# A change to a kernel

A Trainium2 kernel in raw Bass. Each change is traced through the code before it is run; then its result is given, and at the end why.

## The inputs

From the reference program:

~~~python
kernel_name = 'mk_gnn_ffn_d2_gnn_r32_5b02e3'
~~~

The reference program's inputs, by name, type and shape:

~~~text
x: float32 [96, 1024]
src: int32 [3072]
dst: int32 [3072]
edge_type_5: int32 [3072]
L0_gnn_edge_type_weights: float32 [4]
L0_gnn_wq: float32 [1024, 1024]
L0_gnn_bq: float32 [1024]
L0_gnn_wk: float32 [1024, 1024]
L0_gnn_bk: float32 [1024]
L0_gnn_wv: float32 [1024, 1024]
L0_gnn_bv: float32 [1024]
L0_gnn_wiq: float32 [1024, 1024]
L0_gnn_biq: float32 [1024]
L0_gnn_wik: float32 [1024, 1024]
L0_gnn_bik: float32 [1024]
L0_gnn_wiv: float32 [1024, 1024]
L0_gnn_biv: float32 [1024]
L0_gnn_wo: float32 [1024, 1024]
L0_gnn_bo: float32 [1024]
L0_ffn_centroid: float32 [8, 1024]
L0_ffn_Wg: float32 [8, 1024, 2736]
L0_ffn_bg: float32 [8, 2736]
L0_ffn_W1: float32 [8, 1024, 2736]
L0_ffn_b1: float32 [8, 2736]
L0_ffn_W2: float32 [8, 2736, 1024]
L0_ffn_b2: float32 [8, 1024]
L1_gnn_W: float32 [1024, 1024]
L1_gnn_b: float32 [1024]
L1_ffn_rhs: float32 [1024, 1024]
~~~

## The kernel

This version passes the check below. Parts that the changes do not touch are left out, as marked.

~~~python
import numpy as np
import concourse.bass as bass
from concourse import mybir
from contextlib import ExitStack
def gnn_moe_gcn_int8_kernel(nc, x_in, src_in, dst_in, etype_in, etw_in,
                            wq, bq, wk, bk, wv, bv, wiq, biq, wik, bik, wiv, biv, wo, bo,
                            centroid, Wg, bg, W1, b1, W2, b2, gcn_w, gcn_b, rhs_in, out):
    F32, BF16, I32 = mybir.dt.float32, mybir.dt.bfloat16, mybir.dt.int32
    ALU, ACT, AX = mybir.AluOpType, mybir.ActivationFunctionType, mybir.AxisListType
    P = 128
    N, D = x_in.shape
    KD = D // P
    HALF = D // 2
    HC = HALF // P
    NE, _, FF = Wg.shape
    FC = -(-FF // P)
    CW = [min(P, FF - P * c) for c in range(FC)]
    EDGES = src_in.shape[0]
    EC = EDGES // P
    DH = 64
    HEADS = D // DH
    NTYPES = etw_in.shape[0]
    LN_EPS, NEG, INT8_MAX = 1e-5, -1e30, 127.0
    RMAX = bass.bass_isa.ReduceOp.max
# ... lines 25 to 32 stand in the diff
        return sum(CW[c] for c in GROUPS[g])
    LAST_STEP = NG * NE - 1
    def first_unit(t):
        return 0 if isinstance(t, int) and t == 0 else 6 * t - 2
    SQUARES = [wq, wiq, wk, wik, wv, wiv, wo, gcn_w]
    LQ, LIQ, LK, LIK, LV, LIV, LO, LG = range(8)
    HALVES = 2 * len(SQUARES)
    HSLOTS = 4
    WT2_SLOT, EARLY_SLOT = 4, 6
    LOAD_ORDER = [LQ, LIQ, LK, LIK, LV, LIV, LG, LO]
    SECOND = (LIQ, LIK, LIV, LO)
    LAST = {s: max(range(s, HALVES, HSLOTS)) for s in range(HSLOTS)}
    QUADRANT_OUT = (LQ, LK, LV)
    Q, B = 4, 32
    QF = D // Q
    TGROUPS = []
    def add_groups(name, n, first=0):
        for k in range(n):
            TGROUPS.append(((name, k), first if first == "a" else "va"[(first + k) % 2]))
    add_groups("x0", 2)
    add_groups("cols", 1, "a")
    add_groups("edges", 1, "a")
    for hf in range(2):
        add_groups(("w", LO, hf), KD, "a")
    add_groups("probs", 4)
    add_groups("x1", 2)
    add_groups("we", 1)
    add_groups("q", 2)
    TINDEX = {name: i for i, (name, _) in enumerate(TGROUPS)}
    TB = 4
# ... lines 63 to 68 left out
    C_CEN = C_B1 + NE * FC
    NCOLS = C_CEN + KD * NE
    ctx = ExitStack()
    with ctx:
        def sb(name, shape, dt=F32):
# ... lines 74 to 76 left out
        ring_at = -(-nc.sbuf_base // 32) * 32
        ring = sb("ring", [P, SLOTS, SLOT])
# ... lines 79 to 81 left out
        aT = sb("aT", [P, KD, N])
        cols = sb("cols", [P, NCOLS])
        we_b = sb("we_b", [P, NE, N])
        ident = sb("ident", [P, P])
# ... lines 86 to 93 left out
        sc = sb("sc", [N, 8])
        at = {"arena": 0, "ring": 0}
        places = {"arena": arena[:, :], "ring": ring[:, EARLY_SLOT:SLOTS, :].rearrange("p s n -> p (s n)")}
        def carve(rows, n, dt=F32, place="arena"):
# ... lines 98 to 106 left out
        ln = carve(N, D)
        b2_sb = carve(NE, D)
# ... lines 109 to 114 left out
        v2 = carve(N, D)
        outT = linT
        end = at["arena"]
        S = chunked(carve(N, HEADS * N, place="ring"), N)
# ... lines 119 to 124 left out
        e_int = chunked(carve(EC, 3 * P, I32, "ring"), P)
        eT = chunked(carve(P, 4 * EC, place="ring"), EC)
        at["arena"], at["ring"] = start, 0
        bg_rows = chunked(carve(FC, NE * P), P)
        b1_rows = chunked(carve(FC, NE * P), P)
        vec_rows = carve(C_BG, P)
        sq = carve(NE, D)
        cen = carve(NE, D, place="ring")
        at["arena"] = max(end, at["arena"])
# ... lines 134 to 142 left out
        mx = chunked(carve(N, 3 * HEADS), HEADS)
        dist = chunked(carve(N, 8 * NE), NE)
        cmp = carve(N, 3 * NE * NE).rearrange("p (a e f) -> p a e f", e=NE, f=NE)
        weT = carve(NE, N)
        csq = carve(NE, 2)
        at["arena"] = 0
        rhs_q = chunked(carve(P, KD * D, BF16), D)
        rblk = chunked(carve(P, KD * P), P)
        rscale = carve(P, D)
# ... lines 152 to 166 stand in the diff
        h_lo = expert_buffer("h_lo", [HC, N], F32R)
        gate_row = expert_buffer("gate_row", [HALF], F32)
# ... lines 169 to 175 stand in the diff
        qf = ring[0:N, 4, 0:D]
        qb = ring[0:N, 4, D:D + D // 2].bitcast(BF16)
        qT = chunked(ring[:, 4, 2 * D:2 * D + KD * N // 2].bitcast(BF16), N)
        res = ring[0:N, 5, 0:D]
        bank = [ctx.enter_context(nc.psum_tensor(f"bank{i}", [P, HALF], F32)) for i in range(8)]
        tbank, obank, sbank = bank[0:4], bank[4:6], bank[6:8]
        gate_bank, up_bank, gateT_bank, upT_bank = tbank
        acc_bank = obank
        s_const = sem("s_const")
# ... lines 185 to 189 left out
        s_gcnb = sem("s_gcnb")
        s_rblk = sem("s_rblk")
        s_wt = sem("s_wt")
        s_full = [sem(f"s_full{s}") for s in range(SLOTS)]
        s_t = sem("s_t")
        s_tv = sem("s_tv")
        s_ta = sem("s_ta")
        s_o = sem("s_o")
        s_od = sem("s_od")
        s_s = sem("s_s")
# ... lines 200 to 205 left out
        s_ln = sem("s_ln")
# ... lines 207 to 216 left out
        s_csq = sem("s_csq")
        s_xsq = sem("s_xsq")
        s_gd = sem("s_gd")
        s_ga = sem("s_ga")
        s_we = sem("s_we")
        s_init = sem("s_init")
        s_split_x = sem("s_split_x")
        s_hi = sem("s_hi")
        s_lo = sem("s_lo")
        s_unit = sem("s_unit")
# ... lines 227 to 231 left out
        s_hh = sem("s_hh")
# ... lines 233 to 238 left out
        s_rq = sem("s_rq")
# ... lines 240 to 244 left out
        S_KEY, S_ADJ, S_CODE, S_SC, S_PV, S_DIST, S_WE, S_Z, S_ROW = 0, 6, 7, 13, 17, 19, 20, 22, 24
        O_GCN, O_INT8 = 2 * LG, 2 * LG + 2
        ROW_LOADS = 16 * (len(VECTORS) + 5)
        def half_index(m, hf):
            return 2 * LOAD_ORDER.index(m) + hf
        def half_loads(i):
            return 1 if LOAD_ORDER[i // 2] == LO else Q
        def half_loaded(i):
            return 16 * sum(half_loads(j) for j in range(i % HSLOTS, i + 1, HSLOTS))
        def wait_taken(eng, name):
            who, n = taken(TINDEX[name])
            eng.wait_ge(s_tv if who == "v" else s_ta, n)
# ... lines 257 to 262 stand in the diff
                n = kind if t == 0 else 2 + 3 * (t - 1) + kind
                return (n if t <= LAST_STEP else 3 * t - 1) % RAW
            return (2 + kind) % RAW
        def raw_loads(e, s, kind):
            t = NG * e + s
            if isinstance(t, int) and t == 0:
                n = 1
            elif isinstance(t, int) and t > LAST_STEP:
                n = LAST_STEP + 2
            elif kind == GATE:
                n = t
            elif kind == UP:
                n = t + 1
            else:
# ... lines 277 to 302 stand in the diff
        @block.sync
        def _(sp):
            def half_freed(i):
                m, hf = LOAD_ORDER[i // 2], i % 2
                if m != LO:
                    sp.wait_ge(s_wt, i + 1)
                else:
                    sp.wait_ge(s_t, TINDEX[(("w", m, hf), KD - 1)] + 1)
            def small_loads():
                for k, (v, t) in enumerate(((src_in, 0), (dst_in, 1), (etype_in, 2))):
                    sp.dma_start(e_int[:, t, :], v.rearrange("(c j) -> c j", j=P)).then_inc(s_edges, 16)
                sp.wait_ge(s_rows0, 2)
                for i, v in enumerate(VECTORS):
                    rows = vec_rows[i * KD:(i + 1) * KD, :]
                    if i in QUADRANT_OUT:
                        sp.dma_start(rows.rearrange("k (q b) -> k q b", b=B), v.rearrange("(q k b) -> k q b", q=Q, b=B)
                                      ).then_inc(s_rows, 16)
                    else:
                        sp.dma_start(rows, v.rearrange("(k j) -> k j", j=P)).then_inc(s_rows, 16)
                for rows, v in ((bg_rows, bg), (b1_rows, b1)):
                    sp.dma_start(rows[0:FC - 1, :, :], v[:, 0:(FC - 1) * P].rearrange("e (c j) -> c e j", j=P)
                                  ).then_inc(s_rows, 16)
                    sp.dma_start(rows[FC - 1:FC, :, 0:CW[-1]], v[:, (FC - 1) * P:FF].rearrange("e (c j) -> c e j", c=1)
                                  ).then_inc(s_rows, 16)
                sp.dma_start(cen, centroid).then_inc(s_rows, 16)
                sp.dma_start(etw, etw_in.partition_broadcast(N)).then_inc(s_small, 16)
                sp.dma_start(b2_sb, b2).then_inc(s_small, 16)
                sp.dma_start(bo_row, bo.partition_broadcast(1)).then_inc(s_small, 16)
            sp.dma_start(x[:, :], x_in).then_inc(s_x, 16)
            for i in range(HALVES):
                m, hf, s = LOAD_ORDER[i // 2], i % 2, i % HSLOTS
                if i >= HSLOTS:
                    half_freed(i - HSLOTS)
                if i == 2:
                    small_loads()
                if m == LO:
                    sp.dma_start(ring[:, s, :].rearrange("p (c i) -> p c i", i=D),
                                 SQUARES[m][hf * HALF:(hf + 1) * HALF, :].rearrange("(c p) i -> p c i", p=P)
# ... lines 341 to 343 left out
                dst = ring[:, s, :].rearrange("p (o i) -> p o i", i=QF)
                for q in range(Q):
                    nb = HALF // B
                    sp.dma_start(dst[B * q:B * (q + 1), :, :], w[q, :, hf * nb:(hf + 1) * nb, :]
                                 ).then_inc(s_full[s], 16)
            def load_up_like(e, g, slot, src):
                c0, w = GROUPS[g][0] * P, group_width(g)
                sp.dma_start(ring[:, slot, 0:KD * w].rearrange("p (k w) -> p k w", w=w),
                             src[e, :, c0:c0 + w].rearrange("(k p) w -> p k w", p=P)).then_inc(s_full[slot], 16)
            def load_down(e, g, slot):
                w = group_width(g)
                whole, row = w // P, e * FF + GROUPS[g][0] * P
                rows = W2.rearrange("e f d -> (e f) d")
                dst = ring[:, slot, :].rearrange("p (c d) -> p c d", d=D)
                sp.dma_start(dst[:, 0:whole, :], rows[bass.ds(row, whole * P), :].rearrange("(c p) d -> p c d", p=P)
# ... lines 359 to 368 stand in the diff
                t = NG * e + s
                n = 3 * t - 1
                raw_free(n + UP)
                load_up_like(e, s % NG, raw_slot(t, UP), W1[s // NG:NE])
                raw_free(n + DOWN)
                load_down(e, s - 1, raw_slot(t, DOWN))
                if not isinstance(t, int) or t < LAST_STEP:
# ... lines 376 to 391 stand in the diff
            for s_ in range(1, NG):
                load_step(NE - 1, s_)
            raw_free(3 * (LAST_STEP + 1) - 1)
            load_down(NE - 1, NG - 1, raw_slot(LAST_STEP + 1, GATE))
            for hf in range(2):
                sp.wait_ge(s_res, hf + 1)
                sp.dma_start(out[:, hf * HALF:(hf + 1) * HALF], res[:, hf * HALF:(hf + 1) * HALF]).then_inc(s_out, 16)
            sp.wait_ge(s_out, 32)
        @block.gpsimd
        def _(pool):
# ... lines 402 to 408 left out
            link(nc.gpsimd.memset(ident[:, :], 0.0))
            link(nc.gpsimd.affine_select(out=ident[:, :], in_=ident[:, :], compare_op=ALU.not_equal, fill=1.0,
                                         base=0, pattern=[[-1, P]], channel_multiplier=1))
            link(nc.gpsimd.tensor_copy(ident_b[:, :], ident[:, :]))
# ... lines 413 to 431 left out
            for e in range(NE):
# ... lines 433 to 436 left out
                nc.gpsimd.tensor_tensor(rblk, rblk, rinv[:, 0:1, :].to_broadcast([P, KD, P]),
                                        ALU.mult).then_inc(s_rq, 1)
                pool.wait_ge(s_rq, 4 * e + 1)
                nc.gpsimd.tensor_scalar(rblk, rblk, INT8_MAX, -INT8_MAX, ALU.min, ALU.max).then_inc(s_rq, 1)
                pool.wait_ge(s_rq, 4 * e + 2)
                nc.gpsimd.tensor_scalar(rblk, rblk, ROUND, ROUND, ALU.add, ALU.subtract).then_inc(s_rq, 1)
                pool.wait_ge(s_rq, 4 * e + 3)
                nc.gpsimd.tensor_copy(blk_q, rblk).then_inc(s_rq, 1)
                pool.wait_ge(s_rq, 4 * e + 4)
        @block.scalar
        def _(act):
            def deviation(n):
                act.wait_ge(s_var, n + 1)
                nc.scalar.activation(dev[:, :], mv[:, 2:3], ACT.Sqrt).then_inc(s_dev, 1)
            def take(name, dst, src):
                i = TINDEX[name]
                act.wait_ge(s_t, i + 1)
                nc.scalar.copy(dst, src).then_inc(s_ta, 1)
# ... lines 455 to 461 left out
            def take_product(m, hf):
                act.wait_ge(s_o, 2 * m + hf + 1)
                if m == LIV:
                    nc.scalar.copy(v2[:, hf * HALF:(hf + 1) * HALF], obank[hf][0:N, :]).then_inc(s_od, 1)
                    return
                dst = q2T if m == LIQ else k2T if m == LIK else linT
                for c in range(HC):
                    k = hf * HC + c
                    last = nc.scalar.activation(dst[:, k, :], obank[hf][:, c * N:(c + 1) * N], ACT.Identity,
                                                bias=cols[:, m * KD + k:m * KD + k + 1])
                last.then_inc(s_od, 1)
            take(("cols", 0), cols[:, :], tbank[2][:, 0:NCOLS])
            wait_taken(act, ("cols", 0))
            for m in range(LIV):
                take_product(m, 0)
                if m == 0:
                    take(("edges", 0), eT, tbank[3][:, 0:4 * EC].rearrange("p (a c) -> p a c", c=EC))
                take_product(m, 1)
                if m == 1:
                    act.wait_ge(s_spv, 1)
                    nc.scalar.activation(spw[:, 1, :], spw[:, 0, :], ACT.Exp).then_inc(s_spe, 1)
# ... lines 483 to 485 left out
            nc.scalar.activation(sc[:, 5:6], sc[:, 1:2], ACT.Sqrt).then_inc(s_adj, 1)
            act.wait_ge(s_sub, 1)
            nc.scalar.activation(S, S, ACT.Exp).then_inc(s_exp, 1)
            take_product(LIV, 0)
            take_product(LIV, 1)
            take_weights(LO, 0)
            take_weights(LO, 1)
            for j in range(4):
                name = ("probs", j)
# ... lines 495 to 512 stand in the diff
                u = first_unit(t) + j if not (isinstance(t, int) and t > LAST_STEP) else first_unit(t) + j - 4
                if not isinstance(u, int) or u >= UNITS:
                    act.wait_ge(s_unit, u - UNITS + 1)
                raw, hi, _ = unit_views(t, j, g)
                nc.scalar.copy(hi, raw).then_inc(s_hi, 1)
            def step_units(e, s, kind, g):
# ... lines 519 to 524 stand in the diff
                dst, src = ((gate_row, gate_bank), (up_row, up_bank))[kind]
                w = group_width(g)
                nc.scalar.copy(dst[0:N, 0:w], src[0:N, 0:w]).then_inc(s_rowsT, 1)
            def silu_step(e, g):
                act.wait_ge(s_tr, NG * e + g + 1)
                for i, c in enumerate(GROUPS[g]):
                    w = CW[c]
                    last = nc.scalar.activation(silu[0:w, i, :], gateT_bank[0:w, i * N:(i + 1) * N], ACT.Silu,
                                                bias=cols[0:w, bass.ds(e * FC + (C_BG + c), 1)])
                last.then_inc(s_silu, 1)
# ... lines 535 to 541 stand in the diff
                silu_step(e, s - 1)
                step_units(e, s, UP, g)
                h_high(e, s - 1)
                split(t, 4, s - 1, (raw_slot(t, DOWN), raw_loads(e, s, DOWN)))
# ... lines 546 to 555 stand in the diff
                    act_step(e, s_)
            for s_ in range(1, NG):
                act_step(NE - 1, s_)
            t = LAST_STEP + 1
            split(t, 4, NG - 1, (raw_slot(t, GATE), raw_loads(NE, 0, GATE)))
            split(t, 5, NG - 1)
            silu_step(NE - 1, NG - 1)
            act.wait_ge(s_unit, first_unit(t))
            h_high(NE - 1, NG - 1)
            deviation(2)
            act.wait_ge(s_s, S_Z + 2)
            nc.scalar.copy(zT[:, HC:KD, :], sbank[(S_Z + 1) % 2][:, 0:HC * N].rearrange("p (k n) -> p k n", n=N)
                           ).then_inc(s_z, 1)
            deviation(3)
            name = ("q", 1)
            take(name, qT[:, HC:KD, :], tbank[TINDEX[name] % TB][:, :].bitcast(BF16)[:, 0:HC * N]
                 .rearrange("p (k n) -> p k n", n=N))
        @block.vector
        def _(dve):
# ... lines 575 to 579 left out
            def norm(n, dst, quadrant_order=False):
# ... lines 581 to 594 left out
                last.then_inc(s_ln, 1)
            def take(name, dst, src):
                dve.wait_ge(s_t, TINDEX[name] + 1)
                nc.vector.tensor_copy(dst, src).then_inc(s_tv, 1)
            def chunks(v, n=N):
# ... lines 600 to 603 left out
            def later_same_edge(j):
                dve.wait_ge(s_s, S_KEY + j + 1)
# ... lines 606 to 612 left out
            def last_edges(j):
                dve.wait_ge(s_s, S_CODE + j + 1)
                nc.vector.reduce_max(best[:, j, :], sbank[(S_CODE + j) % 2][0:N, 0:4 * N]
                                     .rearrange("p (c m) -> p m c", m=N), AX.X).then_inc(s_sd, 1)
            def adjacency():
                b = sbank[S_ADJ % 2]
                dve.wait_ge(s_s, S_ADJ + 1)
                link(nc.vector.tensor_tensor(adjT[:, :], b[0:N, 0:N], ident[0:N, 0:N], ALU.add))
                nc.vector.tensor_scalar(sc[:, 1:2], b[0:N, N:N + 1], 1.0, None, ALU.add).then_inc(s_sd, 1)
# ... lines 622 to 636 left out
            def scores(r):
                for par in range(2):
                    j = S_SC + 2 * r + par
                    dve.wait_ge(s_s, j + 1)
# ... lines 641 to 646 left out
            def softmax_a():
                dve.wait_ge(s_sd, S_SC + 4)
                link(nc.vector.reduce_max(mx[:, 0, :], S, AX.X))
                nc.vector.tensor_tensor(S, S, heads(mx[:, 0, :]), ALU.subtract).then_inc(s_sub, 1)
# ... lines 651 to 678 left out
            def transpose_weights(i):
# ... lines 680 to 682 left out
                if i >= 4:
                    dve.wait_ge(s_o, 2 * (i // 2 - 2) + 2)
# ... lines 685 to 695 left out
            def edge_rows():
# ... lines 697 to 701 left out
                nc.vector.scalar_tensor_tensor(sq, cen, -0.5, cen, ALU.mult, ALU.mult,
                                               accum_out=csq[:, 0:1]).then_inc(s_csq, 1)
# ... lines 704 to 729 left out
            for j in range(4):
                name = ("probs", j)
                if taken(TINDEX[name])[0] == "v":
                    take(name, PT[:, 4 * j:4 * j + 4, :], chunks(tbank[TINDEX[name] % TB][0:N, 0:4 * N]))
            for hf in range(2):
                j = S_PV + hf
                dve.wait_ge(s_s, j + 1)
                nc.vector.tensor_tensor(outT[:, hf * HC:(hf + 1) * HC, :], chunks(sbank[j % 2][:, 0:HC * N]),
# ... lines 738 to 743 stand in the diff
                nc.vector.tensor_tensor(xs, xs, obank[hf][0:N, :], ALU.add).then_inc(s_od, 1)
            dve.wait_ge(s_od, 2 * LO + 2)
            norm(1, ln)
            name = ("x1", 0)
            take(name, aT[:, 0:HC, :], chunks(tbank[TINDEX[name] % TB][:, 0:HC * N]))
            dve.wait_ge(s_s, S_DIST + 1)
            dve.wait_ge(s_xsq, 1)
            nc.vector.tensor_scalar(dist[:, 4, :], sbank[S_DIST % 2][0:N, 0:NE], -2.0, sc[:, 0:1],
# ... lines 752 to 757 stand in the diff
            mine = dist[:, 1, :].rearrange("p (e f) -> p e f", f=1).to_broadcast([N, NE, NE])
            other = dist[:, 1:2, :].to_broadcast([N, NE, NE])
            link(nc.vector.tensor_tensor(cmp[:, 0, :, :], other, mine, ALU.is_equal))
            link(nc.vector.tensor_tensor(cmp[:, 0, :, :], cmp[:, 0, :, :], cmp[:, 2, :, :], ALU.mult))
            link(nc.vector.tensor_tensor(cmp[:, 1, :, :], other, mine, ALU.is_gt))
            link(nc.vector.tensor_tensor(cmp[:, 1, :, :], cmp[:, 0, :, :], cmp[:, 1, :, :], ALU.add))
            link(nc.vector.reduce_sum(dist[:, 5, :], cmp[:, 1, :, :], AX.X))
            dve.wait_ge(s_ga, 2)
            link(nc.vector.scalar_tensor_tensor(dist[:, 6, :], dist[:, 5, :], 2.0, dist[:, 3, :], ALU.is_lt,
# ... lines 767 to 772 stand in the diff
                dve.wait_ge(s_s, j + 1)
                nc.vector.tensor_copy(we_b[:, hf * 4:hf * 4 + 4, :], chunks(sbank[j % 2][:, 0:4 * N])
                                      ).then_inc(s_sd, 1)
# ... lines 776 to 789 stand in the diff
                for i, c in enumerate(GROUPS[g]):
                    w = CW[c]
                    last = nc.vector.scalar_tensor_tensor(hid[0:w, i, :], upT_bank[0:w, i * N:(i + 1) * N],
                                                          cols[0:w, bass.ds(e * FC + (C_B1 + c), 1)],
                                                          silu[0:w, i, :], ALU.add, ALU.mult)
# ... lines 795 to 806 stand in the diff
                nc.vector.tensor_reduce(rmax, rblk.rearrange("p k n -> p n k"), AX.X, ALU.max,
                                        apply_absolute_value=True).then_inc(s_rmax, 1)
            def rhs_scales(e):
                dve.wait_ge(s_rall, e + 1)
                nc.vector.tensor_scalar(rmax, rinv[:, 1, :], 1e-12, 1.0 / INT8_MAX,
                                        ALU.max, ALU.mult).then_inc(s_rscale, 1)
                dve.wait_ge(s_rscale, e + 1)
                nc.vector.reciprocal(rinv[:, 0, :], rmax).then_inc(s_rinv, 1)
                nc.vector.tensor_copy(rscale[:, bass.ts(e, P)], rmax)
            def dve_step(e, s):
                t, g = NG * e + s, s % NG
                split(t, 0, g)
                split(t, 1, g)
                gated(e, s - 1)
                split(t, 2, g)
                split(t, 3, g)
                h_low(e, s - 1)
                split(t, 4, s - 1)
                if s == 2:
                    rhs_maxima(e)
# ... lines 827 to 834 stand in the diff
            for s_ in range(1, NG):
                dve_step(NE - 1, s_)
            split(LAST_STEP + 1, 4, NG - 1)
            split(LAST_STEP + 1, 5, NG - 1)
            gated(NE - 1, NG - 1)
            h_low(NE - 1, NG - 1)
            for hf in range(2):
                xs = x[:, hf * HALF:(hf + 1) * HALF]
                dve.wait_ge(s_unit, 6 * LAST_STEP + 6)
                nc.vector.tensor_tensor(xs, xs, acc_bank[hf][0:N, :], ALU.add).then_inc(s_acc, 1)
# ... lines 845 to 847 left out
            dve.wait_ge(s_s, j + 1)
            nc.vector.tensor_copy(zT[:, 0:HC, :], chunks(sbank[j % 2][:, 0:HC * N])).then_inc(s_sd, 1)
            dve.wait_ge(s_z, 1)
            dve.wait_ge(s_s, S_ROW + 1)
            nc.vector.tensor_copy(row_sum, sbank[S_ROW % 2][0:1, 0:N]).then_inc(s_sd, 1)
            for hf in range(2):
                xs = x[:, hf * HALF:(hf + 1) * HALF]
                dve.wait_ge(s_o, O_GCN + hf + 1)
                nc.vector.scalar_tensor_tensor(xs, obank[hf][0:N, :], dinv[:, :], xs, ALU.mult,
                                               ALU.add).then_inc(s_od, 1)
            dve.wait_ge(s_od, O_GCN + 2)
            norm(3, qf)
            dve.wait_ge(s_ln, 4)
# ... lines 861 to 865 left out
            nc.vector.tensor_scalar(qb, qf, ROUND, None, ALU.subtract).then_inc(s_q, 1)
            name = ("q", 0)
            take(name, qT[:, 0:HC, :], chunks(tbank[TINDEX[name] % TB][:, :].bitcast(BF16)[:, 0:HC * N]))
            for hf in range(2):
                cut = slice(hf * HALF, (hf + 1) * HALF)
                dve.wait_ge(s_o, O_INT8 + hf + 1)
                link(nc.vector.scalar_tensor_tensor(res[:, cut], obank[hf][0:N, :], sc[:, 6:7], rscale[0:N, cut],
                                                    ALU.mult, ALU.mult))
                nc.vector.tensor_tensor(res[:, cut], res[:, cut], x[:, cut], ALU.add).then_inc(s_res, 1)
        @block.tensor
        def _(pe):
            def open_bank(name):
                i = TINDEX[name]
                if i >= TB:
                    who, n = taken(i - TB)
                    pe.wait_ge(s_tv if who == "v" else s_ta, n)
                return tbank[i % TB]
            def transpose_weights(m, hf):
# ... lines 884 to 886 left out
                for k in range(KD):
# ... lines 888 to 891 left out
                    last.then_inc(s_t, 1)
            def transpose_rows(name, src):
                for hf in range(2):
                    b = open_bank((name, hf))
                    for c in range(HC):
                        k = hf * HC + c
                        last = nc.tensor.transpose(b[:, c * N:(c + 1) * N], src[:, k * P:(k + 1) * P],
                                                   ident[0:N, 0:N])
                    last.then_inc(s_t, 1)
            def side(j):
                if j >= 2:
                    pe.wait_ge(s_sd, j - 1)
                return sbank[j % 2]
            def product(j):
                if j >= 2:
                    pe.wait_ge(s_od, j - 1)
                return obank[j % 2]
            def linear_T(m, hf, src):
# ... lines 910 to 916 left out
                last.then_inc(s_o, 1)
            def linear_rows(b, hf, w, src, bias_l=None, bias_r=None):
# ... lines 919 to 923 left out
                last.then_inc(s_o, 1)
            pe.wait_ge(s_const, 1)
            pe.wait_ge(s_ln, 1)
# ... lines 927 to 936 left out
            last.then_inc(s_t, 1)
            def spread(column, n):
                return column.to_broadcast([column.shape[0], n])
            def spread_keys(j):
# ... lines 941 to 944 left out
                last.then_inc(s_s, 1)
            def count_edges():
# ... lines 947 to 952 left out
                last.then_inc(s_s, 1)
            def spread_codes(j):
# ... lines 955 to 958 left out
                last.then_inc(s_s, 1)
            def scores(r):
                for par in range(2):
                    b = side(S_SC + 2 * r + par)
                    rows = slice(DH * par, DH * (par + 1))
# ... lines 964 to 966 left out
                    last.then_inc(s_s, 1)
            def side_work(f):
                if f == 0:
# ... lines 970 to 973 left out
                    last.then_inc(s_t, 1)
# ... lines 975 to 985 left out
                if f == 7:
                    pe.wait_ge(s_od, 2 * LIK + 2)
# ... lines 988 to 990 left out
            for m in range(LO):
                if m in QUADRANT_OUT:
                    wait_x_stage(pe, "x0")
                else:
                    pe.wait_ge(s_od, 2 * m)
                for hf in range(2):
# ... lines 997 to 999 left out
                    else:
                        linear_T(m, hf, aT if m in QUADRANT_OUT else linT)
                    side_work(2 * m + hf)
            transpose_weights(LO, 0)
            transpose_weights(LO, 1)
            pe.wait_ge(s_prob, 1)
            for j in range(4):
                b = open_bank(("probs", j))
                for i in range(4):
                    last = nc.tensor.transpose(b[0:N, i * N:(i + 1) * N], S[:, 4 * j + i, :], ident[0:N, 0:N])
                last.then_inc(s_t, 1)
            for j in range(4):
                wait_taken(pe, ("probs", j))
            for hf in range(2):
                b = side(S_PV + hf)
                for h in range(8 * hf, 8 * hf + 8):
                    last = nc.tensor.matmul(b[DH * (h % 2):DH * (h % 2 + 1), (h // 2 % 4) * N:(h // 2 % 4 + 1) * N],
                                            v2[:, h * DH:(h + 1) * DH], PT[:, h, :], start=True, stop=True)
                last.then_inc(s_s, 1)
            pe.wait_ge(s_sd, S_PV + 2)
            for k in (KD - 2, KD - 1):
                wait_taken(pe, (("w", LO, 1), k))
# ... lines 1022 to 1052 stand in the diff
                                            stop=(stop and i == 2))
                return last
            def wide(t, kind, g, first):
                b = (gate_bank, up_bank)[kind]
                w = group_width(g)
                for h in range(2):
                    pe.wait_ge(s_lo, first + 2 * kind + h + 1)
                    _, hi, lo = unit_views(t, 2 * kind + h, g)
                    for i in range(KD // 2):
                        k = h * (KD // 2) + i
                        last = multiply(b[0:N, 0:w], (x_hi[:, k, :], x_lo[:, k, :]), (hi[:, i, :], lo[:, i, :]),
                                        k == 0, k == KD - 1)
                    last.then_inc(s_unit, 1)
# ... lines 1066 to 1077 stand in the diff
                pe.wait_ge(s_rowsT, 2 * t + 2)
                for row, b in ((gate_row, gateT_bank), (up_row, upT_bank)):
                    for i, c in enumerate(GROUPS[g]):
                        last = nc.tensor.transpose(b[0:CW[c], i * N:(i + 1) * N], row[0:N, i * P:i * P + CW[c]],
                                                   ident[0:N, 0:N])
                last.then_inc(s_tr, 1)
            def pe_step(e, s):
                t, g = NG * e + s, s % NG
                first = first_unit(t)
                wide(t, GATE, g, first)
                wide(t, UP, g, first)
                pe.wait_ge(s_hl, t)
# ... lines 1090 to 1097 stand in the diff
                for s_ in range(1, NG + 1):
                    pe_step(e, s_)
            for s_ in range(1, NG):
                pe_step(NE - 1, s_)
            t = LAST_STEP + 1
            pe.wait_ge(s_hl, t)
            down(t, 0, NG - 1, first_unit(t))
            down(t, 1, NG - 1, first_unit(t) + 1, end=True)
            pe.wait_ge(s_ln, 3)
            for hf in range(2):
                b = side(S_Z + hf)
                for c in range(HC):
                    k = hf * HC + c
                    last = nc.tensor.matmul(b[:, c * N:(c + 1) * N], ln_t[:, k * P:(k + 1) * P], adjT[:, :],
                                            start=True, stop=True)
                last.then_inc(s_s, 1)
            nc.tensor.matmul(side(S_ROW)[0:1, 0:N], ones[0:N, 0:1], adjT[:, :], start=True, stop=True).then_inc(s_s, 1)
            pe.wait_ge(s_z, 1)
            pe.wait_ge(s_gcnb, 16)
            pe.wait_ge(s_sd, S_Z + 2)
            for hf in range(2):
                linear_rows(product(O_GCN + hf), hf, weights(LG), zT, row_sum, gcn_row[:, hf * HALF:(hf + 1) * HALF])
            pe.wait_ge(s_q, 1)
            for hf in range(2):
                b = open_bank(("q", hf))[:, :].bitcast(BF16)
                for c in range(HC):
                    k = hf * HC + c
                    last = nc.tensor.transpose(b[:, c * N:(c + 1) * N], qb[:, k * P:(k + 1) * P], ident_b[0:N, 0:N])
                last.then_inc(s_t, 1)
            wait_x_stage(pe, "q")
            pe.wait_ge(s_rq, 4 * NE)
            for hf in range(2):
# ... lines 1130 to 1133 left out
                last.then_inc(s_o, 1)
# ... lines 1135 to 1139 left out
def kernel(**inputs):
# ... lines 1141 to 1146 left out
    for name in _INS:
        a = _np.ascontiguousarray(inputs[name])
        arrays[f"in_{name}_dram"] = a
        args.append(nc.dram_tensor(f"in_{name}_dram", a.shape, _mybir.dt.from_np(a.dtype), kind="ExternalInput").ap())
    for i, (shape, dtype) in enumerate(_OUTS):
        dt = _mybir.dt.from_np(_np.dtype(dtype))
        args.append(nc.dram_tensor(f"out_{i}_dram", shape, dt, kind="ExternalOutput").ap())
# ... lines 1154 to 1157 left out
~~~

## The check

Each version is built for the chip and then run in the instruction-level simulator with its race detector on. The run must end, and the outputs must be finite and agree with the reference within bounds. A version can fail by a data race, a semaphore race, a deadlock, NaN or inf, wrong values, a read of memory that it has not written, or a refusal by the build. The simulator fills memory that was never written with NaN and refuses most reads of bytes that still belong to an earlier tile. The race detector takes semaphore waits and drains, with what follows from them, as order. Queue order serves between TensorE's matmuls and transposes, except in the row-tile case below; on another engine it does not order a compute instruction's write after an earlier compute instruction's read, whatever the distance. It also counts as data races, when nothing orders them, two engines on one PSUM bank and 32-partition quadrant, reads included; two matmuls from different row tiles of one tiling mode into one bank and quadrant; and two Pool instructions in which different Q7 cores both read or both write the same 16 partitions, the cores being counted from each operand's start partition. A wait on an engine's compute instruction covers its earlier compute instructions. Most reads of SBUF or PSUM bytes last written under another tensor's name are refused, padding included.

## Change 1, to the kernel above

~~~diff
--- before.py
+++ after.py
@@ -25,8 +25,8 @@
     ROUND = 1.5 * 2.0 ** 23
     SCALE = 1.0 / float(np.sqrt(np.float32(DH)))
     SLOTS, SLOT, RAW = 8, HC * D, 3
-    UNIT, UNITS = SLOT // 2, 3
-    GROUPS = [range(0, 4), range(4, 8), range(8, 12), range(12, 16), range(16, 19), range(19, 22)]
+    UNIT, UNITS = SLOT // 2, 4
+    GROUPS = [range(g, min(g + HC, FC)) for g in range(0, FC, HC)]
     NG = len(GROUPS)
     GATE, UP, DOWN = range(3)
     def group_width(g):
@@ -152,15 +152,19 @@
         gcn_row = carve(1, D)
         rmax = carve(P, P)
         rinv = chunked(carve(P, 2 * P), P)
-        ex_at = [ring_at + RAW * SLOT * 4]
+        ex_at = [0]
         def expert_buffer(name, shape, dt):
-            v = nc.alloc_sbuf_tensor_at(name, [P] + shape, dt, offset=ex_at[0])
+            v = nc.alloc_sbuf_tensor_at(name, [P] + shape, dt, offset=ring_at + ex_at[0])
             ex_at[0] += int(np.prod(shape)) * 4
-            assert ex_at[0] <= ring_at + SLOTS * SLOT * 4
+            assert ex_at[0] <= SLOTS * SLOT * 4
             return v
         F32R = mybir.dt.float32r
-        w_hi = expert_buffer("w_hi", [UNITS, UNIT], F32R)
-        w_lo = expert_buffer("w_lo", [UNITS, UNIT], F32R)
+        w_hi, w_lo = [], []
+        for u, slot in enumerate((EARLY_SLOT, EARLY_SLOT + 1, HSLOTS - 1, WT2_SLOT)):
+            ex_at[0] = slot * SLOT * 4
+            w_hi.append(expert_buffer(f"w_hi{u}", [UNIT], F32R))
+            w_lo.append(expert_buffer(f"w_lo{u}", [UNIT], F32R))
+        ex_at[0] = (WT2_SLOT + 1) * SLOT * 4
         x_hi = expert_buffer("x_hi", [KD, N], F32R)
         x_lo = expert_buffer("x_lo", [KD, N], F32R)
         h_hi = expert_buffer("h_hi", [HC, N], F32R)
@@ -169,7 +173,7 @@
         up_row = expert_buffer("up_row", [HALF], F32)
         silu = expert_buffer("silu", [HC, N], F32)
         hid = expert_buffer("hid", [HC, N], F32)
-        h_full = expert_buffer("h_full", [HC, N], F32)
+        assert ex_at[0] <= EARLY_SLOT * SLOT * 4
         ln_t = ring[0:N, 1, 0:D]
         zT = chunked(ring[:, 2, 0:KD * N], N)
         row_sum = ring[0:1, 3, 0:N]
@@ -257,6 +261,7 @@
         def early_tenants_gone(eng):
             eng.wait_ge(s_sd, S_WE + 2)
             eng.wait_ge(s_init, 1)
+        rhs_blocks = rhs_in.rearrange("(k p) (b n) -> b p k n", p=P, n=P)
         RAW_HALVES = {s: half_loaded(LAST[s]) // 16 for s in range(RAW)}
         def raw_slot(t, kind):
             if isinstance(t, int):
@@ -277,26 +282,31 @@
                 n = (NG + 1) * e + s + 1 + s // NG
             slot = raw_slot(t, kind)
             return 16 * (n + RAW_HALVES[slot])
+        def down_chunks(g, h):
+            chunks, first = GROUPS[g], -(-len(GROUPS[g]) // 2)
+            return chunks[first:] if h else chunks[:first]
         def unit_views(t, j, g):
             if isinstance(t, int) and t == 0:
                 u = j
             elif isinstance(t, int) and t > LAST_STEP:
                 u = first_unit(t) + j - 4
             else:
-                u = 1 + j
+                s = g + 1 if j >= 4 else g
+                u = first_unit(s + NG) + j
             kind, h = j // 2, j % 2
             if isinstance(t, int) and t > LAST_STEP:
                 slot = raw_slot(t, GATE)
             else:
                 slot = raw_slot(t, kind)
             if kind == DOWN:
-                n, w = (2, 2)[h] if len(GROUPS[g]) - 2 * h >= 2 else 1, D
+                n, w = len(down_chunks(g, h)), D
             else:
                 n, w = KD // 2, group_width(g)
-            at = h * (2 * D if kind == DOWN else n * w)
+            at = h * (len(down_chunks(g, 0)) * D if kind == DOWN else n * w)
             cut = lambda v: v.rearrange("p (k w) -> p k w", w=w)
+            assert first_unit(NG + 1) % UNITS == first_unit(1) % UNITS
             u %= UNITS
-            return cut(ring[:, slot, at:at + n * w]), cut(w_hi[:, u, 0:n * w]), cut(w_lo[:, u, 0:n * w])
+            return cut(ring[:, slot, at:at + n * w]), cut(w_hi[u][:, 0:n * w]), cut(w_lo[u][:, 0:n * w])
         def wait_x_stage(eng, n):
             wait_taken(eng, (n, 0))
             wait_taken(eng, (n, 1))
@@ -359,10 +369,6 @@
                              ).then_inc(s_full[slot], 16)
                 if w % P:
                     sp.dma_start(dst[0:w % P, whole, :], rows[bass.ds(row + whole * P, w % P), :]).then_inc(s_full[slot], 16)
-            def load_block(e):
-                if not isinstance(e, int):
-                    sp.wait_ge(s_rq, 4 * e)
-                sp.dma_start(rblk, rhs_in.rearrange("(k p) (b n) -> b p k n", p=P, n=P)[e]).then_inc(s_rblk, 16)
             def raw_free(n):
                 sp.wait_ge(s_lo, 2 * n - 2 * RAW + 2)
             def load_step(e, s):
@@ -376,16 +382,14 @@
                     raw_free(n + 3)
                     load_up_like(e, (s + 1) % NG, raw_slot(t + 1, GATE), Wg[(s + 1) // NG:NE])
                 if s == NG:
-                    load_block(e + 1)
+                    sp.wait_ge(s_rq, 4 * (e + 1))
+                    sp.dma_start(rblk, rhs_blocks[e + 1]).then_inc(s_rblk, 16)
             half_freed(LAST[0])
             load_up_like(0, 0, 0, Wg)
             half_freed(LAST[1])
             load_up_like(0, 0, 1, W1)
             half_freed(LAST[2])
             load_up_like(0, 1, 2, Wg)
-            early_tenants_gone(sp)
-            load_block(0)
-            sp.dma_start(gcn_row, gcn_b.partition_broadcast(1)).then_inc(s_gcnb, 16)
             with sp.Fori(0, NE - 1) as e:
                 for s_ in range(1, NG + 1):
                     load_step(e, s_)
@@ -495,18 +499,6 @@
                 if taken(TINDEX[name])[0] == "a":
                     take(name, PT[:, 4 * j:4 * j + 4, :],
                          tbank[TINDEX[name] % TB][0:N, 0:4 * N].rearrange("p (h n) -> p h n", n=N))
-            deviation(1)
-            act.wait_ge(s_ln, 2)
-            nc.scalar.activation(v2, ln, ACT.Square, accum_out=sc[:, 0:1]).then_inc(s_xsq, 1)
-            name = ("x1", 1)
-            take(name, aT[:, HC:KD, :], tbank[TINDEX[name] % TB][:, 0:HC * N].rearrange("p (k n) -> p k n", n=N))
-            act.wait_ge(s_gd, 1)
-            nc.scalar.activation(dist[:, 1, :], dist[:, 0, :], ACT.Sqrt).then_inc(s_ga, 1)
-            act.wait_ge(s_gd, 2)
-            nc.scalar.activation(dist[:, 3, :], dist[:, 2, :], ACT.Exp).then_inc(s_ga, 1)
-            name = ("x1", 0)
-            wait_x_stage(act, "x1")
-            nc.scalar.copy(x_hi[:, :, :], aT[:, :, :]).then_inc(s_split_x, 1)
             def split(t, j, g, loaded=None):
                 if loaded is not None:
                     act.wait_ge(s_full[loaded[0]], loaded[1])
@@ -519,6 +511,22 @@
                 t = NG * e + s
                 split(t, 2 * kind, g, (raw_slot(t, kind), raw_loads(e, s, kind)))
                 split(t, 2 * kind + 1, g)
+            act.wait_ge(s_s, S_PV + 2)
+            step_units(0, 0, GATE, 0)
+            split(0, 2, 0, (raw_slot(0, UP), raw_loads(0, 0, UP)))
+            act.wait_ge(s_o, 2 * LO + 2)
+            split(0, 3, 0)
+            deviation(1)
+            act.wait_ge(s_ln, 2)
+            nc.scalar.activation(v2, ln, ACT.Square, accum_out=sc[:, 0:1]).then_inc(s_xsq, 1)
+            name = ("x1", 1)
+            take(name, aT[:, HC:KD, :], tbank[TINDEX[name] % TB][:, 0:HC * N].rearrange("p (k n) -> p k n", n=N))
+            wait_x_stage(act, "x1")
+            nc.scalar.copy(x_hi[:, :, :], aT[:, :, :]).then_inc(s_split_x, 1)
+            act.wait_ge(s_gd, 1)
+            nc.scalar.activation(dist[:, 1, :], dist[:, 0, :], ACT.Sqrt).then_inc(s_ga, 1)
+            act.wait_ge(s_gd, 2)
+            nc.scalar.activation(dist[:, 3, :], dist[:, 2, :], ACT.Exp).then_inc(s_ga, 1)
             def take_row(t, kind, g):
                 first = first_unit(t)
                 act.wait_ge(s_unit, first + 2 * kind + 2)
@@ -535,7 +543,7 @@
             def h_high(e, g):
                 act.wait_ge(s_hf, NG * e + g + 1)
                 n = len(GROUPS[g])
-                nc.scalar.copy(h_hi[:, 0:n, :], h_full[:, 0:n, :]).then_inc(s_hh, 1)
+                nc.scalar.copy(h_hi[:, 0:n, :], hid[:, 0:n, :]).then_inc(s_hh, 1)
             def act_step(e, s):
                 t, g = NG * e + s, s % NG
                 step_units(e, s, GATE, g)
@@ -546,10 +554,10 @@
                 take_row(t, GATE, g)
                 split(t, 5, s - 1)
                 take_row(t, UP, g)
-            act.wait_ge(s_o, 2 * LO + 2)
-            step_units(0, 0, GATE, 0)
-            step_units(0, 0, UP, 0)
             take_row(0, GATE, 0)
+            early_tenants_gone(act)
+            nc.scalar.dma_start(rblk, rhs_blocks[0]).then_inc(s_rblk, 16)
+            nc.scalar.dma_start(gcn_row, gcn_b.partition_broadcast(1)).then_inc(s_gcnb, 16)
             take_row(0, UP, 0)
             with act.Fori(0, NE - 1) as e:
                 for s_ in range(1, NG + 1):
@@ -738,6 +746,13 @@
                                         cols[:, LIV * KD + hf * HC:LIV * KD + (hf + 1) * HC]
                                         .rearrange("p (k n) -> p k n", n=1).to_broadcast([P, HC, N]),
                                         ALU.add).then_inc(s_sd, 1)
+            def split(t, j, g):
+                u = first_unit(t) + j if not (isinstance(t, int) and t > LAST_STEP) else first_unit(t) + j - 4
+                dve.wait_ge(s_hi, u + 1)
+                raw, hi, lo = unit_views(t, j, g)
+                nc.vector.tensor_tensor(lo, raw, hi.bitcast(F32), ALU.subtract).then_inc(s_lo, 1)
+            for j in range(3):
+                split(0, j, 0)
             for hf in range(2):
                 xs = x[:, hf * HALF:(hf + 1) * HALF]
                 dve.wait_ge(s_o, 2 * LO + hf + 1)
@@ -752,6 +767,9 @@
                                     ALU.mult, ALU.add).then_inc(s_sd, 1)
             dve.wait_ge(s_sd, S_DIST + 1)
             nc.vector.tensor_scalar(dist[:, 0, :], dist[:, 4, :], 1e-12, None, ALU.max).then_inc(s_gd, 1)
+            dve.wait_ge(s_split_x, 1)
+            nc.vector.tensor_tensor(x_lo[:, :, :], aT[:, :, :], x_hi[:, :, :].bitcast(F32), ALU.subtract
+                                    ).then_inc(s_split_x, 1)
             dve.wait_ge(s_ga, 1)
             link(nc.vector.reduce_max(sc[:, 2:3], dist[:, 1, :], AX.X))
             nc.vector.tensor_scalar(dist[:, 2, :], dist[:, 1, :], sc[:, 2:3], None, ALU.subtract).then_inc(s_gd, 1)
@@ -767,6 +785,7 @@
                                                 ALU.mult, accum_out=sc[:, 3:4]))
             link(nc.vector.reciprocal(sc[:, 4:5], sc[:, 3:4]))
             nc.vector.tensor_scalar(dist[:, 7, :], dist[:, 6, :], sc[:, 4:5], None, ALU.mult).then_inc(s_we, 1)
+            split(0, 3, 0)
             take(("we", 0), weT, tbank[TINDEX[("we", 0)] % TB][0:NE, 0:N])
             for hf in range(2):
                 j = S_WE + hf
@@ -776,14 +795,6 @@
             dve.wait_ge(s_adj, 1)
             link(nc.vector.reciprocal(dinv[:, :], sc[:, 5:6]))
             link(nc.vector.tensor_scalar(adjT[:, :], adjT[:, :], dinv[:, :], None, ALU.mult))
-            dve.wait_ge(s_split_x, 1)
-            nc.vector.tensor_tensor(x_lo[:, :, :], aT[:, :, :], x_hi[:, :, :].bitcast(F32), ALU.subtract
-                                    ).then_inc(s_split_x, 1)
-            def split(t, j, g):
-                u = first_unit(t) + j if not (isinstance(t, int) and t > LAST_STEP) else first_unit(t) + j - 4
-                dve.wait_ge(s_hi, u + 1)
-                raw, hi, lo = unit_views(t, j, g)
-                nc.vector.tensor_tensor(lo, raw, hi.bitcast(F32), ALU.subtract).then_inc(s_lo, 1)
             def gated(e, g):
                 t = NG * e + g
                 dve.wait_ge(s_silu, t + 1)
@@ -795,12 +806,12 @@
                 last.then_inc(s_hid, 1)
                 dve.wait_ge(s_hid, t + 1)
                 n = len(GROUPS[g])
-                nc.vector.tensor_tensor(h_full[:, 0:n, :], hid[:, 0:n, :],
+                nc.vector.tensor_tensor(hid[:, 0:n, :], hid[:, 0:n, :],
                                         we_b[:, bass.ds(e, 1), :].to_broadcast([P, n, N]), ALU.mult).then_inc(s_hf, 1)
             def h_low(e, g):
                 dve.wait_ge(s_hh, NG * e + g + 1)
                 n = len(GROUPS[g])
-                nc.vector.tensor_tensor(h_lo[:, 0:n, :], h_full[:, 0:n, :], h_hi[:, 0:n, :].bitcast(F32),
+                nc.vector.tensor_tensor(h_lo[:, 0:n, :], hid[:, 0:n, :], h_hi[:, 0:n, :].bitcast(F32),
                                         ALU.subtract).then_inc(s_hl, 1)
             def rhs_maxima(e):
                 dve.wait_ge(s_rblk, 16 * e + 16)
@@ -827,8 +838,6 @@
                 if s == 3:
                     rhs_scales(e)
                 split(t, 5, s - 1)
-            for j in range(4):
-                split(0, j, 0)
             with dve.Fori(0, NE - 1) as e:
                 for s_ in range(1, NG + 1):
                     dve_step(e, s_)
@@ -1022,31 +1031,6 @@
             pe.wait_ge(s_small, 48)
             for hf in range(2):
                 linear_rows(product(2 * LO + hf), hf, weights(LO), outT, ones[0:1, 0:N], bo_row[:, hf * HALF:(hf + 1) * HALF])
-            pe.wait_ge(s_ln, 2)
-            transpose_rows("x1", ln)
-            wait_x_stage(pe, "x1")
-            pe.wait_ge(s_csq, 1)
-            b = side(S_DIST)
-            for k in range(KD):
-                nc.tensor.matmul(b[0:N, 0:NE], aT[:, k, :], cols[:, C_CEN + k * NE:C_CEN + (k + 1) * NE],
-                                 start=(k == 0), stop=False)
-            nc.tensor.matmul(b[0:N, 0:NE], spread(csq[:, 0:1], N), ident[0:NE, 0:NE], start=False, stop=True).then_inc(s_s, 1)
-            pe.wait_ge(s_we, 1)
-            b = open_bank(("we", 0))
-            nc.tensor.transpose(b[0:NE, 0:N], dist[:, 7, :], ident[0:N, 0:N]).then_inc(s_t, 1)
-            wait_taken(pe, ("we", 0))
-            for hf in range(2):
-                b = side(S_WE + hf)
-                for i in range(4):
-                    last = nc.tensor.matmul(b[:, i * N:(i + 1) * N], spread(ident[0:NE, 4 * hf + i:4 * hf + i + 1], P), weT, start=True, stop=True)
-                last.then_inc(s_s, 1)
-            pe.wait_ge(s_od, O_GCN)
-            for hf in range(2):
-                last = nc.tensor.matmul(acc_bank[hf][0:N, :], weT, b2_sb[:, hf * HALF:(hf + 1) * HALF],
-                                        start=True, stop=False)
-            last.then_inc(s_init, 1)
-            for i in range(TINDEX[("q", 0)] - TB, TINDEX[("q", 0)]):
-                wait_taken(pe, TGROUPS[i][0])
             def multiply(b, x_parts, w_parts, start, stop):
                 for i, (xp, wp) in enumerate(((0, 0), (1, 0), (0, 1))):
                     last = nc.tensor.matmul(b, x_parts[xp], w_parts[wp], start=(start and i == 0),
@@ -1066,12 +1050,13 @@
             def down(t, h, g, u, end=False):
                 pe.wait_ge(s_lo, u + 1)
                 _, hi, lo = unit_views(t, 4 + h, g)
-                chunks_ = list(GROUPS[g])[2 * h:2 * h + 2]
+                chunks_ = down_chunks(g, h)
                 for i, c in enumerate(chunks_):
+                    at = c - GROUPS[g][0]
                     rows = slice(0, CW[c])
                     for hf in range(2):
                         cut = slice(hf * HALF, (hf + 1) * HALF)
-                        last = multiply(acc_bank[hf][0:N, :], (h_hi[rows, 2 * h + i, :], h_lo[rows, 2 * h + i, :]),
+                        last = multiply(acc_bank[hf][0:N, :], (h_hi[rows, at, :], h_lo[rows, at, :]),
                                         (hi[rows, i, cut], lo[rows, i, cut]), False, end and i == len(chunks_) - 1)
                 last.then_inc(s_unit, 1)
             def to_columns(t, g):
@@ -1090,8 +1075,33 @@
                 down(t, 0, s - 1, first + 4)
                 to_columns(t, g)
                 down(t, 1, s - 1, first + 5)
+            pe.wait_ge(s_ln, 2)
+            transpose_rows("x1", ln)
+            wait_x_stage(pe, "x1")
+            pe.wait_ge(s_csq, 1)
+            b = side(S_DIST)
+            for k in range(KD):
+                nc.tensor.matmul(b[0:N, 0:NE], aT[:, k, :], cols[:, C_CEN + k * NE:C_CEN + (k + 1) * NE],
+                                 start=(k == 0), stop=False)
+            nc.tensor.matmul(b[0:N, 0:NE], spread(csq[:, 0:1], N), ident[0:NE, 0:NE], start=False, stop=True).then_inc(s_s, 1)
             pe.wait_ge(s_split_x, 2)
             wide(0, GATE, 0, 0)
+            pe.wait_ge(s_we, 1)
+            b = open_bank(("we", 0))
+            nc.tensor.transpose(b[0:NE, 0:N], dist[:, 7, :], ident[0:N, 0:N]).then_inc(s_t, 1)
+            wait_taken(pe, ("we", 0))
+            for hf in range(2):
+                b = side(S_WE + hf)
+                for i in range(4):
+                    last = nc.tensor.matmul(b[:, i * N:(i + 1) * N], spread(ident[0:NE, 4 * hf + i:4 * hf + i + 1], P), weT, start=True, stop=True)
+                last.then_inc(s_s, 1)
+            pe.wait_ge(s_od, O_GCN)
+            for hf in range(2):
+                last = nc.tensor.matmul(acc_bank[hf][0:N, :], weT, b2_sb[:, hf * HALF:(hf + 1) * HALF],
+                                        start=True, stop=False)
+            last.then_inc(s_init, 1)
+            for i in range(TINDEX[("q", 0)] - TB, TINDEX[("q", 0)]):
+                wait_taken(pe, TGROUPS[i][0])
             wide(0, UP, 0, 0)
             to_columns(0, 0)
             with pe.Fori(0, NE - 1) as e:
~~~

### Trace

1. Hunks in order.
 - `UNITS` 3→4; `GROUPS` becomes runs of `HC`.
 - Unit buffers become lists `w_hi[u]`, `w_lo[u]` placed in ring slots 6, 7, 3, 4. The other expert buffers start at slot 5.
 - `h_full` goes, and `hid` is scaled in place.
 - `rhs_blocks`, `down_chunks` and a new `unit_views` indexing.
 - SP: `load_block` inlined for later experts; the first `rblk` and `gcn_row` loads leave SP.
 - ACT: units 0 to 3 are split before the routing work; `x_hi` moves before `s_gd`; the two loads are issued from ACT.
 - DVE: splits 0 to 2 before the LO residual, `x_lo` after `s_gd`, split 3 after `s_we`.
 - PE: routing work moves below the helper definitions, with `wide(0, GATE, 0, 0)` ahead of the `we` transpose; `down` uses `down_chunks`.

2. Shapes. `scores` and `probs` cover 16 heads, so D=1024, KD=8, HALF=512, HC=4, SLOT=4096 floats and UNIT=2048. The old groups end at 22, so FC=22. The new groups are 0-3, 4-7, 8-11, 12-15, 16-19, 20-21: NG stays 6. A gate unit is 4*512=2048 floats and a down unit at most 2*1024=2048, so both fit. `w_hi[u]` plus `w_lo[u]` is 4096 floats, exactly one slot.

3. Does slot 5 hold the rest? `x_hi`, `x_lo` take 16N floats, `h_hi`, `h_lo`, `silu`, `hid` 16N, and the two rows 1024: 32N+1024 ≤ 4096 needs N ≤ 96. In bytes, N=96 gives 12288+4096=16384, precisely a slot. N is 96, from the input list's `x: float32 [96, 1024]`. Dropping `h_full` (4N) is needed only for N above 85, which fits N=96. The assert either holds or refuses the build; this is a residual risk.

4. Unit numbers. For t=0, u=0..3; t=1 has first_unit 4, so 4..9; t=2 has 10..15. In `unit_views`, g=1, j=0 gives first_unit(7)=40, slot 0, and real unit 4 is slot 0. For a down call, g=s-1: s=1, j=4 gives 44, slot 0, and real unit 8 is slot 0. s=6 has g=0 for j<4: first_unit(6)=34, slot 2, matching. One expert advances 36 units, 0 mod 4, so every `Fori` trip agrees. The tail t=48 gives units 286 and 287, slots 2 and 3; t=47 ended at 285. The list index is always a Python int.

5. Does the ring of four units guard reuse? ACT waits `s_unit, u - UNITS + 1`, so unit 4 waits 1, when unit 0 is consumed. PE waited `s_lo` for unit 0, so both writers were finished as well. DVE's `lo` follows `s_hi`.

6. Does the looser wait expose `h_hi`? `h_high` in step t follows the split of j=3, whose wait is first+3-4+1 = first. That count means all units of the preceding step, `down(...,1)` included, are done. The tail has `act.wait_ge(s_unit, first_unit(t))`. The new count is only just enough, and it is enough.

7. `hid` in place. `gated` writes `hid`, waits `s_hid`, multiplies in place, then raises `s_hf`. ACT reads after `s_hf`, and `h_low` reads after `s_hh`. The next `gated` write on DVE follows `h_low`'s read, which queue order does not cover. It waits `s_silu`, hence `s_tr` of `to_columns(t)`, issued after `pe.wait_ge(s_hl, t)`, so the read is ordered. In the last group chunk 21 may write fewer than 128 rows; the multiply then rescales old rows written in full by the earlier groups under the same name, and PE takes only `rows`.

8. The last down group. `len` 2 gives `down_chunks` [20] and [21], at offsets 0 and D. `load_down` puts chunk 20 in dst row 0 and the partial chunk in row 1. The DMA count stays two, as `raw_loads`' `s // NG` expects. Unloaded partitions hold older `ring` data. In `down`, `at = c - GROUPS[g][0]` picks h columns 0 and 1, and for four-chunk groups 0,1 then 2,3. The indices agree.

9. Early unit writes. Units 0 and 1 overlay slots 6 and 7, home of `S`, `e_int`, `eT`, `cen`. ACT waits `s_s, S_PV + 2`. PE reaches that after reading S, after `wait_taken` on all probs from both engines, and after `side` waits `s_sd`≥17. A wait on an engine's later compute instruction covers its earlier compute instructions, so printed readers are gone. Left-out lines place further tenants there; nothing printed reads them later. Unit 2 is slot 3, whose last load is half 15, LO half 1; PE transposed it before the PV matmuls. Unit 3 is slot 4, the `WT2_SLOT` region, written after `s_o, 2 * LO + 2`, when the LO products are done. Slot 5 is first written later still.

10. Can the new order cycle? ACT's three splits need `s_full`, which SP supplies after `s_wt` waits that are already met. DVE splits 0 to 2 need `s_hi` 1..3. DVE's PV adds come before them, so PE gets `s_sd` 19 and runs LO. ACT then splits unit 3, runs `deviation(1)`, squares and takes x1, and writes `x_hi` before waiting `s_gd`. DVE raises `s_gd` 1, waits `s_split_x` 1, writes `x_lo`, and only then waits `s_ga` 1, which ACT supplies. PE needs `s_split_x` 2 and `s_lo` 2: both are available. DVE's split 3 needs `s_hi` 4, already raised, so it precedes `take(("we", 0), ...)` safely.

11. PE tail. `wide(0, GATE)` raises `s_unit` 2; ACT's `take_row(0, GATE, 0)` passes. ACT then holds for `s_sd` 22 and `s_init`; before those PE waits only on DVE and on takes already made. ACT proceeds, PE does `wide(0, UP)`, and `to_columns` gets `s_rowsT` 2. The chain ends.

12. Banks. x1 has indices 24, 25 (tbank 0, 1), `we` 26 (tbank 2). `wide(0, GATE)` writes tbank 0 after `wait_x_stage(pe, "x1")`. ACT reads gate_bank while PE uses tbank 2, sbank, obank or tbank 1: different banks. `to_columns` writes tbanks 2 and 3 after the `wait_taken` loop for 23..26. The PSUM page of the Trainium skill makes same bank and quadrant the collision unit; none is shared.

13. ACT-issued loads. `rblk` and `gcn_row` overlay arena tenants such as `v2`. ACT's own earlier uses need completion, not queue order: DVE waited `s_ga` 2 before raising `s_sd` 22, and ACT waits that. `s_init` covers `weT` and `b2_sb`. The Trainium skill's DMA page allows plain loads from ACT. For `s_rblk`, SP's next increment waits `s_rq, 4 * (e + 1)`, which follows Pool's use of the loaded block, so increments never overlap.

14. End overlays: `row_sum` in slot 3 and `qf` in slot 4 are written after `s_unit` 288, when units 286 and 287 are finished; `res` in slot 5 is later.

15. No fault follows from the printed lines. The riskiest new access is ACT writing units 0 to 2 over softmax and weight tenants while PE still has LO to run; `act.wait_ge(s_s, S_PV + 2)` closes it. The slot 5 fit and unseen ring tenants remain as doubt. The forecast is a pass.

Verdict before the run: it passes the check (chance of passing: 80 in 100).

### Result

The version passed the check.

## Why change 1 passed

A near version failed with a data race:

~~~text
RaceCondition: Single-core race (core 0)
WRITE(w_hi1_51) without proper synchronization with prior op READ(w_hi1_51) which is DVE instruction #234, but this WRITE is only synchronized with DVE instructions through #232.
Prior Instruction I-1770 : DVE TensorTensor wait:S[s_hi]>=R[DVE_tmp_1767] out=[dt.float32r@w_lo1_52_set:[[2048, 128], [1, 2048]]] in=[dt.float32@ring_set+4096:[[32768, 128], [1, 2048]], dt.float32@w_hi1_51_set:[[2048, 128], [1, 2048]]] op=AluOpType.subtract  update:S[s_lo]++1
[cut]
~~~

From that version to this one:

~~~diff
--- before.py
+++ after.py
@@ -292,5 +292,6 @@
                 u = first_unit(t) + j - 4
             else:
-                u = 1 + j
+                s = g + 1 if j >= 4 else g
+                u = first_unit(s + NG) + j
             kind, h = j // 2, j % 2
             if isinstance(t, int) and t > LAST_STEP:
@@ -304,4 +305,5 @@
             at = h * (len(down_chunks(g, 0)) * D if kind == DOWN else n * w)
             cut = lambda v: v.rearrange("p (k w) -> p k w", w=w)
+            assert first_unit(NG + 1) % UNITS == first_unit(1) % UNITS
             u %= UNITS
             return cut(ring[:, slot, at:at + n * w]), cut(w_hi[u][:, 0:n * w]), cut(w_lo[u][:, 0:n * w])
~~~

The easiest place to break is the buffer index inside the loops after `UNITS` became 4. ACT's wait, `act.wait_ge(s_unit, u - UNITS + 1)`, uses the true unit number, while `unit_views` chooses the buffer. The two must agree modulo 4.

A step has six units, so its first buffer is no longer fixed: `first_unit(1)` = 4 gives 0 and `first_unit(2)` = 10 gives 2. `u = first_unit(s + NG) + j` follows this. An expert advances 36 units, 0 modulo 4, which the added assert tests.

The near version kept `u = 1 + j`. That suited three buffers, since 6t-2 is always 1 modulo 3. With four, j = 0..5 takes buffers 1, 2, 3, 0, 1, 2, and the next step begins at 1 again, two units after j = 4. The wait covers only the unit four back.

The message fits: the read of `w_hi1` takes `ring_set+4096`, slot 1, which is the loop's DOWN slot, so it is j = 4. The write is likely the next step's j = 0 copy on ACT; the message does not print that instruction. It was ordered with DVE only through #232, not #234. The deciding rule comes from code and message: a buffer that another engine reads may be rewritten only after a wait covering its last reader.

On a chip. No chip run of this version is shown, and a pass in the simulator leaves that open.

The trace in hindsight. The forecast was right. Step 4 decided it, with step 5. Recounted: 40 and 44 are both 0 modulo 4, matching units 4 and 8; 34 gives 2; an expert adds 36; the tail is 286 and 287. 

The pass settles the doubt of step 3: the slot 5 assert held, so N is at most 96. Step 9 rested partly on left-out lines about tenants of slots 6 and 7, and the run reported no race there.

To carry over. When the number of rotating buffers changes, recompute the buffer index of every step and loop trip modulo the new count, and check that it names the same unit as the semaphore wait that frees the buffer.
